# A change to a kernel

A Trainium2 kernel in raw Bass. Each change is traced through the code before it is run; then its result is given, and at the end why.

## The inputs

From the reference program:

~~~python
kernel_name = 'mk_conv_seq_d2_conv_nchw64_r2_2a6a9c'
~~~

The reference program's inputs, by name, type and shape:

~~~text
x: float32 [8, 32, 128, 128]
L0_conv_conv_w: float32 [72, 32]
L0_conv_bn_gamma: float32 [72]
L0_conv_bn_beta: float32 [72]
L0_conv_bn_mean: float32 [72]
L0_conv_bn_var: float32 [72]
L0_conv_lamb_l: float32 [32]
L0_conv_lamb_h: float32 [32]
L0_conv_inside_all: float32 [32, 1, 1]
L1_conv_w1: float32 [32, 32, 20, 20]
~~~

## The kernel

This version passes the check below. Parts that the changes do not touch are left out, as marked.

~~~python
from contextlib import ExitStack
import numpy as np
import concourse.bass as bass
from concourse import mybir
N, C, H = 8, 32, 128
MODES = 20
GROUPS, TAPS = 8, 9
J, Q, S = 4, 3, 2
SQ = S * Q
PLANE = SQ * MODES
HALFP = Q * MODES
HALF = 33
NW = 2 * HALF
NF = MODES + 1
TRIPLES = 12
BPAD = 32
REACH = 4
LOWER = 12
SLOTS = 12
EDGE = SLOTS - 1
LANES = MODES + 1
MAIN = EDGE * LANES
NTAB = MAIN + 9
FILTERS = GROUPS * TAPS
KROWS = 80
FREQ = ([2, 1, 0, 19, 18, 3, 4, 5, 15, 16, 17], [6, 7, 8, 12, 13, 14, 9, 10, 11, None, None])
FORWARD = ((2, -1), (5, 1), (0, 1), (6, 1))
MIRROR = ((2, 1), (10, -1), (5, -1), (8, -1))
DC_SLOT = 2
O_LT = 0
O_RU = O_LT + 2 * 64
O_BT = O_RU + 4 * 64
O_L = O_BT + N * N
O_EYE = O_L + 6 * 64
O_EX = O_EYE + 4 * C
O_TW = O_EX + J * PLANE
O_LH = O_TW + NW
O_TURN = O_LH + 3 * H
NC128 = O_TURN + S * Q * C
P_TAB = 0
P_OWN = 4 * NTAB
P_LH = P_OWN + 3 * C
P_BN = P_LH + 3 * C
NPAR = P_BN + 4
def frequency(s, j, q):
    a = min(Q * j + q, MODES // 2)
    return a if s == 0 else (MODES - a) % MODES
def column(s, b):
    return b if s == 0 else (MODES - b) % MODES
# ... lines 50 to 52 left out
def gaussian():
    k = np.exp(-0.5 * np.arange(-REACH, REACH + 1, dtype=np.float32) ** 2)
    return (k / k.sum()).astype(np.float64)
def blur_matrix(n):
    k = gaussian()
    m = np.zeros((n, n))
    for o in range(n):
        for i in range(2 * REACH + 1):
            m[o, min(max(o + i - REACH, 0), n - 1)] += k[i]
    return m
def constants():
# ... lines 64 to 70 left out
    for half in range(2):
# ... lines 72 to 76 left out
    lt = np.tile(lt.reshape(H // 2, 2 * 64), (2, 1))
    ru = np.zeros((2, H, 2, 32))
# ... lines 79 to 85 left out
    ru = ru.reshape(2, 4, 32, 64).transpose(0, 2, 1, 3).reshape(64, 4 * 64)
    ru = np.tile(ru, (2, 1))
    ls = np.zeros((2, 2, 32, 6, 2, 32 * 2))
    for half in range(2):
# ... lines 90 to 116 left out
    for half in range(2):
# ... lines 118 to 123 left out
        half, (at, step) = j // 2, FORWARD[j]
# ... lines 125 to 134 left out
    for half in range(2):
# ... lines 136 to 168 left out
    wide = np.zeros((128, NC128), np.float32)
    order = np.arange(C).reshape(C // 2, 2).T.reshape(-1)
    wide[:, O_LT:O_RU] = lt
    wide[:, O_RU:O_BT] = ru
    wide[:, O_BT:O_L] = blur_matrix(N).T.reshape(1, -1)
    wide[:, O_L:O_EYE] = lsum
    wide[:, O_EYE:O_EX] = eye
    wide[:, O_EX:O_TW] = ex
# ... lines 177 to 189 left out
def hartley_conv_kernel(nc, x, wide, narrow, conv_wt, mix_w, out):
    fp32 = mybir.dt.float32
    ALU = mybir.AluOpType
    ACT = mybir.ActivationFunctionType
    HC = C // 2
    RING = 3
    def view(ap, *dims):
        return bass.AP(tensor=ap.tensor, offset=ap.offset, ap=[ap.ap[0], *[list(d) for d in dims]])
    def from_(n, least):
        return not isinstance(n, int) or n >= least
    ctx = ExitStack()
    with ctx:
        def sb(name, shape):
            return ctx.enter_context(nc.sbuf_tensor(name, shape, fp32))
        def sem(name):
            return ctx.enter_context(nc.semaphore(name))
        x_ring = sb("x_ring", [128, RING, HC, 2, H])
        k_wide = sb("k_wide", [128, NC128])
        k_tab = sb("k_tab", [KROWS, NPAR])
        conv_sb = sb("conv_sb", [C, FILTERS])
        w_sb = sb("w_sb", [128, S * Q * MODES, C])
# ... lines 211 to 219 left out
        lf = sb("lf", [96, 1])
        warm = sb("warm", [KROWS, 1])
        kb = sb("kb", [KROWS, C])
        parts = sb("parts", [128, 2, 2, HALFP])
        spread = sb("spread", [128, N, PLANE])
        acc = sb("acc", [128, N, PLANE])
        idle = sb("idle", [128, 256])
        mixin = sb("mixin", [128, HALFP, J, 3, N])
        mixed = sb("mixed", [Q * C, N, S * J, BPAD])
        modes = sb("modes", [128, 2, (C + 2) * NF + 1])
        cols = sb("cols", [128, 2, TRIPLES, NW])
        rows = sb("rows", [128, 2, C // 2, 2, H])
        ps = ctx.enter_context(nc.psum_tensor("ps", [128, 8, 512], fp32))
        tables_in, turn_in, filter_in, sums_in, rest_in = map(
            sem, ("tables_in", "turn_in", "filter_in", "sums_in", "rest_in"))
        weights_in = [sem(f"weights_in{i}") for i in range(2)]
        x_in = [sem(f"x_in{i}") for i in range(2 * RING)]
        idle_ready, cleared = sem("idle_ready"), sem("cleared")
        s1_done, y_out, s2_done, spec_out = map(sem, ("s1_done", "y_out", "s2_done", "spec_out"))
        setup, root_done, logit_done, lf_done, kb_done, coef_done = map(
            sem, ("setup", "root_done", "logit_done", "lf_done", "kb_done", "coef_done"))
        edge_done, edges_out, prod_done, basis_done, basis_out, sums_done, parts_done = map(
            sem, ("edge_done", "edges_out", "prod_done", "basis_done", "basis_out", "sums_done", "parts_done"))
        spread_done, acc_done, last_share = map(sem, ("spread_done", "acc_done", "last_share"))
        zeroed, mixin_dve, mixin_act, mix_done, mixed_act, mixed_dve = map(
            sem, ("zeroed", "mixin_dve", "mixin_act", "mix_done", "mixed_act", "mixed_dve"))
        gaps_zero, turned, modes_act, modes_dve, t_done, cols_act, cols_dve = map(
            sem, ("gaps_zero", "turned", "modes_act", "modes_dve", "t_done", "cols_act", "cols_dve"))
        f_done, rows_act, rows_dve = map(sem, ("f_done", "rows_act", "rows_dve"))
        out_done = [sem(f"out_done{i}") for i in range(2)]
        B_Z, B_COEF, B_SMALL = 4, 6, 7
        AT_LOGIT, AT_BASIS, AT_SUM = 0, 16, 64
        B_T, B_F = 3, (5, 6, 7)
        B_TURN, B_MIX = 1, 5
        def const(offset, *dims):
            return view(k_wide[:, offset:offset + 1], *dims)
        block = ctx.enter_context(nc.Block())
        CHUNKS = [(s, r, 6 if s == 0 else 5) for s in range(3) for r in range(2)]
        PLACED = (1, 1, 2, 2, 3, 3)
        ROUND = 3
        @block.sync
        def _(sp):
            by_pair = x.rearrange("n (i e) (k r) w -> n (e k) i (r w)", e=2, r=2)
            def load(n, g):
                u = n % RING
                if n >= RING:
                    sp.wait_ge(s1_done, 2 * (n - RING) + g + 1)
                sp.dma_start(x_ring[:, u, 8 * g:8 * g + 8, :, :].rearrange("p i r w -> p i (r w)"),
                             by_pair[n, :, 8 * g:8 * g + 8, :]).then_inc(x_in[2 * u + g], 16)
            load(0, 0)
            sp.dma_start(k_wide[:, O_RU:O_BT], wide[:, O_RU:O_BT]).then_inc(turn_in, 16)
            load(0, 1)
            load(1, 0)
            sp.dma_start(k_tab[:, :], narrow).then_inc(filter_in, 16)
            sp.dma_start(conv_sb[:, :], conv_wt).then_inc(filter_in, 16)
            load(1, 1)
            sp.dma_start(k_wide[:, O_BT:O_TW], wide[:, O_BT:O_TW]).then_inc(sums_in, 16)
            load(2, 0)
            load(2, 1)
            part = S * Q * MODES // 2
            for n in range(3, N):
                for g in range(2):
                    load(n, g)
            for i in range(2):
                cut = slice(i * part, (i + 1) * part)
                sp.dma_start(w_sb[:, cut, :], mix_w[:, cut, :]).then_inc(weights_in[i], 16)
            sp.dma_start(k_wide[:, O_TW:], wide[:, O_TW:]).then_inc(rest_in, 16)
            to_pair = out.rearrange("n (k g) h w -> n k (g h w)", g=2).rearrange("n k (q e) -> n q k e", e=2 * H)
            def store(n, u):
                for s in range(3):
                    sp.wait_ge(rows_act, n * ROUND + PLACED[2 * s])
                    sp.wait_ge(rows_dve, n * ROUND + PLACED[2 * s])
                    pairs = to_pair[bass.ds(n, 1), :, s:HC:3, :].rearrange("a q k e -> q (a k) e")
                    sp.dma_start(pairs, rows[:, u, s:HC:3, :, :].rearrange("q k r w -> q k (r w)")
                                 ).then_inc(out_done[u], 16)
            for n in range(2):
                store(n, n)
            with sp.Fori(1, N // 2) as it:
                for u in range(2):
                    store(it * 2 + u, u)
            for u in range(2):
                sp.wait_ge(out_done[u], 48 * (N // 2))
        @block.tensor
        def _(pe):
            def keep_busy(count):
                for _ in range(count):
                    nc.tensor.matmul(ps[:, 0, 0:256], idle[:, 0:128], idle[:, :], start=True, stop=True)
# ... lines 307 to 320 left out
            def stage2(n, g):
                if n == 0 and g == 0:
                    pe.wait_ge(turn_in, 16)
                pe.wait_ge(y_out, 2 * n + g + 1)
                if n > 0 and g == 0:
                    pe.wait_ge(spec_out, n)
                for block_w in range(4):
                    for t in range(2):
                        rows_in = slice(64 * t, 64 * t + 64)
                        for half in range(2):
                            last = nc.tensor.matmul(
                                view(ps[64 * half:64 * half + 64, B_Z + t, 8 * g:8 * g + 1], (1, 8), (16, SLOTS)),
                                k_wide[rows_in, O_RU + 64 * block_w:O_RU + 64 * block_w + 64],
                                y_sb[rows_in, g, :, block_w, half * SLOTS:(half + 1) * SLOTS],
                                start=(block_w == 0), stop=(block_w == 3))
                last.then_inc(s2_done, 1)
            def logits(n):
                if n == 0:
                    pe.wait_ge(filter_in, 32)
                pe.wait_ge(spec_out, n + 1)
                if n > 0:
                    pe.wait_ge(parts_done, n)
                nc.tensor.matmul(ps[0:FILTERS, B_SMALL, AT_LOGIT:AT_LOGIT + 1], conv_sb[:, :],
                                 spec[0:C, n % 2, DC_SLOT, 0:1], start=True, stop=True).then_inc(logit_done, 1)
            def coefficients(n):
                pe.wait_ge(kb_done, n + 1)
                if n > 0:
                    pe.wait_ge(prod_done, n)
                for quad in range(4):
                    last = nc.tensor.matmul(ps[32 * quad:32 * quad + 32, B_COEF, 0:NTAB], kb[:, :],
                                            k_tab[:, P_TAB + quad * NTAB:P_TAB + (quad + 1) * NTAB],
                                            start=True, stop=True)
                last.then_inc(coef_done, 1)
            def edge_sums(n):
                if n == 0:
                    pe.wait_ge(sums_in, 16)
                pe.wait_ge(edges_out, n + 1)
                for k in range(3):
                    for side in range(2):
                        i = 3 * side + k
                        last = nc.tensor.matmul(ps[64 * side:64 * side + 64, B_SMALL, AT_BASIS:AT_BASIS + C],
                                                const(O_L + 64 * i, (1, 64)), edges_t[:, i, :],
                                                start=(k == 0), stop=(k == 2))
                last.then_inc(basis_done, 1)
            def mode_sums(n):
                pe.wait_ge(prod_done, n + 1)
                pe.wait_ge(basis_out, n + 1)
                u = n % 2
                def out_at(j, lo, hi):
                    return ps[32 * j:32 * j + 32, B_SMALL, AT_SUM + lo:AT_SUM + hi]
                def plus_minus(half, sign):
                    return const(O_EYE + (half * 2 + sign) * C, (1, C))
                for j in range(J):
                    at, step = FORWARD[j]
                    nc.tensor.matmul(out_at(j, 0, PLANE), plus_minus(j // 2, 0),
                                     view(prod[:, u, at, 0:1], (0, 2), (step * LANES, Q), (1, MODES)),
                                     start=True, stop=False)
                for pl in range(2):
                    for j in range(J):
                        at, step = MIRROR[j]
                        nc.tensor.matmul(out_at(j, pl * HALFP, (pl + 1) * HALFP), plus_minus(j // 2, 1 - pl),
                                         view(prod[:, u, at, MODES:MODES + 1], (step * LANES, Q), (-1, MODES)),
                                         start=False, stop=False)
                for j in range(J):
                    last = nc.tensor.matmul(out_at(j, 0, PLANE), basis[:, :], const(O_EX + j * PLANE, (1, PLANE)),
                                            start=False, stop=True)
                last.then_inc(sums_done, 1)
            pe.wait_ge(idle_ready, 1)
            keep_busy(6)
# ... lines 390 to 401 left out
                stage2(n, 0)
                if n > 0:
                    coefficients(n - 1)
            stage2(N - 1, 1)
            edge_sums(N - 2)
            mode_sums(N - 2)
            logits(N - 1)
            keep_busy(2)
            coefficients(N - 1)
            keep_busy(3)
            edge_sums(N - 1)
            mode_sums(N - 1)
            pe.wait_ge(rest_in, 16)
            keep_busy(8)
            for half in weights_in:
                pe.wait_ge(half, 16)
            pe.wait_ge(mixin_dve, 1)
            pe.wait_ge(mixin_act, 1)
            for b in range(MODES):
                for q in range(Q):
                    at = (b % 8) * 2 * J * N
                    for s in range(S):
                        last = nc.tensor.matmul(
                            view(ps[q * C:(q + 1) * C, B_MIX + b // 8, at:at + 1], (1, 2 * J * N)),
                            w_sb[:, (s * Q + q) * MODES + b, :],
                            mixin[:, q * MODES + b, :, 1 - s:3 - s, :], start=(s == 0), stop=(s == 1))
                if b % 8 == 7 or b == MODES - 1:
                    last.then_inc(mix_done, 1)
            def turn(n):
                if from_(n, 1):
                    pe.wait_ge(modes_act, n)
                    pe.wait_ge(modes_dve, n)
                for s in range(S):
                    for j in range(J):
                        here = [q for q in range(Q) if (Q * j + q <= MODES // 2 if s == 0
                                                        else 0 < Q * j + q < MODES // 2)]
                        a = Q * j + here[0] if s == 0 else MODES - (Q * j + here[-1])
                        first = here[0] if s == 0 else Q - 1 - here[-1]
                        size = len(here) * C
                        for quad in range(4):
                            to = a + quad % 2
                            bank, slot = (0, to) if to < LOWER else (1, to - LOWER)
                            last = nc.tensor.matmul(
                                ps[32 * quad:32 * quad + 32, B_TURN + bank, slot * C:slot * C + size],
                                mixed[:, n, s * J + j, :],
                                k_wide[0:Q * C, O_TURN + (s * Q + first) * C:O_TURN + (s * Q + first) * C + size],
                                start=True, stop=True)
                last.then_inc(turned, 1)
            def await_modes(n):
                pe.wait_ge(modes_act, n + 1)
                pe.wait_ge(modes_dve, n + 1)
                if from_(n, 1):
                    pe.wait_ge(cols_act, n)
                    pe.wait_ge(cols_dve, n)
            def to_columns(n, u):
                for t in range(TRIPLES):
                    first = t // 6 * HC + t % 6 * 3
                    for half in (slice(0, 64), slice(64, 128)):
                        last = nc.tensor.matmul(ps[half, B_T + t // 6, (t % 6) * NW:(t % 6 + 1) * NW],
                                                modes[half, u, first * NF:first * NF + 64],
                                                k_wide[half, O_TW:O_TW + NW], start=True, stop=True)
                    if t in (5, TRIPLES - 1):
                        last.then_inc(t_done, 1)
            def to_rows(n, u, part, next_columns=False):
                if part == 0:
                    pe.wait_ge(cols_act, n + 1)
                    pe.wait_ge(cols_dve, n + 1)
                for k in range(3 * part, 3 * part + 3):
                    s, r, nt = CHUNKS[k]
                    if k >= 3:
                        pe.wait_ge(rows_dve if k % 2 == 0 else rows_act, n * ROUND + PLACED[k - 3])
                    elif from_(n, 1):
                        pe.wait_ge(rows_dve if k % 2 == 0 else rows_act, (n - 1) * ROUND + PLACED[k + 3])
                    if k == 2 and next_columns:
                        await_modes(n + 1)
                    for g in range(2):
                        last = nc.tensor.matmul(ps[64 * g:64 * g + 64, B_F[k % 3], 0:nt * NW],
                                                const(O_LH + s * H + r * H // 2, (1, H // 2)),
                                                cols[:, u, 6 * g:6 * g + nt, :], start=True, stop=True)
                    last.then_inc(f_done, 1)
            keep_busy(2)
            pe.wait_ge(gaps_zero, 1)
            pe.wait_ge(mixed_dve, 1)
            pe.wait_ge(mixed_act, 1)
            turn(0)
            keep_busy(2)
            await_modes(0)
            to_columns(0, 0)
            turn(1)
            for n in range(N):
                to_rows(n, n % 2, 0, next_columns=n + 1 < N)
                if n + 1 < N:
                    to_columns(n + 1, (n + 1) % 2)
                if n + 2 < N:
                    turn(n + 2)
                to_rows(n, n % 2, 1)
        def place_modes(copy, bank, u):
            lo, size = (0, LOWER) if bank == 0 else (LOWER, NF - LOWER)
            return copy(view(modes[:, u, lo:lo + 1], (NF, C), (1, size)),
                        view(ps[:, B_TURN + bank, 0:1], (1, C), (C, size)))
        def place_rows(copy, k, u):
            s, r, nt = CHUNKS[k]
            return copy(view(rows[:, u, s, r, 0:1], (3 * 2 * H, nt), (H - HALF, 2), (1, HALF)),
                        view(ps[:, B_F[k % 3], 0:1], (NW, nt), (HALF, 2), (1, HALF)))
        def unmix(copy, bank):
            b0, nb = bank * 8, min(8, MODES - bank * 8)
            copy(view(mixed[:, 0, 0, b0:b0 + 1], (BPAD, J), (S * J * BPAD, N), (1, nb)),
                 view(ps[0:Q * C, B_MIX + bank, 0:1], (2 * N, J), (1, N), (2 * J * N, nb)))
            skip = 0
            if bank == 0:
                skip = 1
                copy(view(mixed[:, 0, J, 0:1], (BPAD, J), (S * J * BPAD, N)),
                     view(ps[0:Q * C, B_MIX, N:N + 1], (2 * N, J), (1, N)))
            first, at = MODES - b0 - skip, N + skip * 2 * J * N
            return copy(view(mixed[:, 0, J, first:first + 1], (BPAD, J), (S * J * BPAD, N), (-1, nb - skip)),
                        view(ps[0:Q * C, B_MIX + bank, at:at + 1], (2 * N, J), (1, N), (2 * J * N, nb - skip)))
        def place_parts(copy, j):
            part = slice(C * j, C * j + C)
            return copy(view(mixin[part, 0, j, 0, 0:1], (N, 2), (J * 3 * N, Q * MODES), (1, N)),
                        view(acc[part, 0, 0:1], (Q * MODES, 2), (1, Q * MODES), (PLANE, N)))
        def place_minus_odd(j):
            part = slice(C * j, C * j + C)
            return nc.scalar.mul(view(mixin[part, 0, j, 2, 0:1], (J * 3 * N, Q * MODES), (1, N)),
                                 view(acc[part, 0, 0:1], (1, Q * MODES), (PLANE, N)), -1.0)
        @block.scalar
        def _(act):
            act.dma_start(k_wide[:, O_LT:O_RU], wide[:, O_LT:O_RU]).then_inc(tables_in, 16)
            def filters(n):
                act.wait_ge(logit_done, n + 1)
                nc.scalar.activation(lf[0:FILTERS, :], ps[0:FILTERS, B_SMALL, AT_LOGIT:AT_LOGIT + 1], ACT.Tanh,
                                     bias=bn[0:FILTERS, 5:6], scale=bn[0:FILTERS, 4:5]).then_inc(lf_done, 1)
                act.wait_ge(lf_done, n + 1)
                if n > 0:
                    act.wait_ge(coef_done, n)
                nc.scalar.mul(kb[:, :], gmask[:, :], lf[0:KROWS, :]).then_inc(kb_done, 1)
            def keep_basis(n):
                act.wait_ge(basis_done, n + 1)
                if n > 0:
                    act.wait_ge(sums_done, n)
                nc.scalar.copy(basis[:, :], ps[:, B_SMALL, AT_BASIS:AT_BASIS + C]).then_inc(basis_out, 1)
            def keep_parts(n):
                act.wait_ge(sums_done, n + 1)
                if n > 1:
                    act.wait_ge(acc_done, n - 1)
                nc.scalar.copy(view(parts[:, n % 2, 0, 0:1], (1, PLANE)),
                               ps[:, B_SMALL, AT_SUM:AT_SUM + PLANE]).then_inc(parts_done, 1)
            act.wait_ge(setup, 1)
            nc.scalar.activation(bn[:, 1:2], bn[:, 0:1], ACT.Sqrt).then_inc(root_done, 1)
            act.wait_ge(root_done, 1)
            nc.scalar.activation(warm[:, :], bn[:, 1:2], ACT.Tanh)
            act.wait_ge(setup, 4)
            for n in range(N):
                if n > 0:
                    keep_basis(n - 1)
                    keep_parts(n - 1)
                filters(n)
            keep_basis(N - 1)
            keep_parts(N - 1)
            act.wait_ge(last_share, 1)
            act.wait_ge(zeroed, 2)
            for j in range(J):
                last = place_minus_odd(j)
            last.then_inc(mixin_act, 1)
            act.wait_ge(mix_done, 1)
            unmix(nc.scalar.copy, 0)
            act.wait_ge(mix_done, 3)
            unmix(nc.scalar.copy, 2).then_inc(mixed_act, 1)
            def modes_step(n, u):
                act.wait_ge(turned, n + 1)
                if from_(n, 2):
                    act.wait_ge(t_done, n * 2 - 2)
                place_modes(nc.scalar.copy, 0, u).then_inc(modes_act, 1)
            def cols_step(n, u):
                act.wait_ge(t_done, n * 2 + 1)
                nc.scalar.copy(cols[:, u, 0:6, :], ps[:, B_T, 0:6 * NW]).then_inc(cols_act, 1)
            def rows_step(n, u, it, chunks):
                if from_(it, 1) and chunks[0] < 3:
                    act.wait_ge(out_done[u], it * 48)
                for k in chunks:
                    act.wait_ge(f_done, n * 6 + k + 1)
                    place_rows(nc.scalar.copy, k, u).then_inc(
                        rows_act, 1)
            def write_step(n, u, it):
                rows_step(n, u, it, (0, 2))
                cols_step(n + 1, 1 - u)
                modes_step(n + 2, u)
                rows_step(n, u, it, (4,))
            modes_step(0, 0)
            cols_step(0, 0)
            modes_step(1, 1)
            for n in (0, 1):
                write_step(n, n, 0)
            with act.Fori(1, N // 2 - 1) as it:
                for u in range(2):
                    write_step(it * 2 + u, u, it)
# ... lines 597 to 601 left out
        def _(dve):
            tt = nc.vector.tensor_tensor
            nc.vector.memset(idle[:, :], 0.5).then_inc(idle_ready, 1)
            nc.vector.memset(lf[:, :], 1.0)
            nc.vector.memset(edges[:, :, :], 0.0).then_inc(cleared, 1)
            def turn_rows(n, g):
                dve.wait_ge(s1_done, 2 * n + g + 1)
                if n > 0:
                    dve.wait_ge(s2_done, 2 * (n - 1) + g + 1)
                nc.vector.transpose(view(y_sb[:, g, 0, 0, 0:1], (1, 1024)),
                                    view(ps[:, 2 * g, 0:1], (1, 1024))).then_inc(y_out, 1)
            def turn_columns(n):
                dve.wait_ge(s2_done, 2 * n + 2)
                if n > 1:
                    dve.wait_ge(prod_done, n - 1)
                nc.vector.transpose(view(spec[:, n % 2, 0, 0:1], (1, SLOTS * 32)),
                                    view(ps[:, B_Z, 0:1], (16, SLOTS), (512, 2), (1, 16))).then_inc(spec_out, 1)
            def products(n):
                u = n % 2
                dve.wait_ge(coef_done, n + 1)
                dve.wait_ge(spec_out, n + 1)
                if n > 0:
                    dve.wait_ge(edges_out, n)
                else:
                    dve.wait_ge(cleared, 1)
                tt(edges[:, 0:3, 0:LANES + 2], view(spec[:, u, EDGE, 0:1], (0, 3), (1, LANES + 2)),
                   view(ps[:, B_COEF, MAIN:MAIN + 1], (1, 3), (0, LANES + 2)), ALU.mult)
                tt(view(edges[:, 3, 0:1], (32, 3), (EDGE, 2), (1, EDGE)),
                   view(spec[:, u, 0, LANES:LANES + 1], (0, 3), (1, 2), (32, EDGE)),
                   view(ps[:, B_COEF, MAIN + 3:MAIN + 4], (1, 3), (3, 2), (0, EDGE)), ALU.mult).then_inc(edge_done, 1)
                dve.wait_ge(edge_done, n + 1)
                if n > 0:
                    dve.wait_ge(basis_done, n)
                nc.vector.transpose(view(edges_t[:, 0, 0:1], (1, 6 * 32)),
                                    view(edges[:, 0, 0:1], (1, 6 * 32))).then_inc(edges_out, 1)
                if n > 1:
                    dve.wait_ge(sums_done, n - 1)
                tt(prod[:, u, :, :], spec[:, u, 0:EDGE, 0:LANES],
                   view(ps[:, B_COEF, 0:1], (LANES, EDGE), (1, LANES)), ALU.mult).then_inc(prod_done, 1)
            turn_rows(0, 0)
            turn_rows(0, 1)
            dve.wait_ge(filter_in, 32)
            def bn_at(i):
                return k_tab[:, P_BN + i:P_BN + i + 1]
            def row_of(i):
                return k_tab[:, P_LH + i * C:P_LH + (i + 1) * C]
            def own(i):
                return k_tab[:, P_OWN + i * C:P_OWN + (i + 1) * C]
            nc.vector.tensor_scalar(bn[:, 0:1], bn_at(3), 1e-5, None, ALU.add).then_inc(setup, 1)
            nc.vector.scalar_tensor_tensor(gain[:, 0, :], row_of(2), 1.0, row_of(0), op0=ALU.add, op1=ALU.mult)
            tt(gain[:, 1, :], row_of(2), row_of(0), ALU.mult)
            nc.vector.scalar_tensor_tensor(gain[:, 2, :], row_of(1), 1.0, own(1), op0=ALU.add,
                                           op1=ALU.mult).then_inc(setup, 1)
            dve.wait_ge(setup, 2)
            tt(gain[:, 0, :], gain[:, 0, :], own(0), ALU.mult)
            tt(gain[:, 1, :], gain[:, 1, :], own(2), ALU.mult)
            dve.wait_ge(root_done, 1)
            nc.vector.reciprocal(bn[:, 2:3], bn[:, 1:2]).then_inc(setup, 1)
            dve.wait_ge(setup, 3)
            tt(bn[:, 3:4], bn[:, 2:3], bn_at(0), ALU.mult)
            tt(gmask[:, :], gain[:, 0, :], gain[:, 1, :], ALU.add).then_inc(cleared, 1)
            dve.wait_ge(cleared, 2)
            tt(gmask[:, :], gmask[:, :], gain[:, 2, :], ALU.add)
            nc.vector.tensor_scalar(bn[:, 4:5], bn[:, 3:4], 1.0 / (H * H), None, ALU.mult)
            tt(bn[:, 0:1], bn[:, 3:4], bn_at(2), ALU.mult).then_inc(cleared, 1)
            dve.wait_ge(cleared, 3)
            tt(bn[:, 5:6], bn_at(1), bn[:, 0:1], ALU.subtract).then_inc(setup, 1)
            for n in range(1, N):
                turn_rows(n, 0)
                turn_columns(n - 1)
                turn_rows(n, 1)
                products(n - 1)
            turn_columns(N - 1)
            products(N - 1)
            dve.wait_ge(acc_done, N - 1)
            dve.wait_ge(parts_done, N)
            share = blur_matrix(N)[:, N - 1]
            for k in np.flatnonzero(share):
                last = nc.vector.scalar_tensor_tensor(
                    acc[:, int(k), :], view(parts[:, 1, 0, 0:1], (1, PLANE)), float(share[k]), acc[:, int(k), :],
                    op0=ALU.mult, op1=ALU.add)
            last.then_inc(last_share, 1)
            dve.wait_ge(last_share, 1)
            dve.wait_ge(zeroed, 2)
            for j in range(J):
                last = place_parts(nc.vector.tensor_copy, j)
            last.then_inc(mixin_dve, 1)
            for quad in range(4):
                bank, slot = (1, NF - 1 - LOWER) if quad % 2 == 0 else (0, 0)
                last = nc.vector.memset(ps[32 * quad:32 * quad + 32, B_TURN + bank, slot * C:slot * C + C], 0.0)
            last.then_inc(gaps_zero, 1)
            dve.wait_ge(mix_done, 2)
            unmix(nc.vector.tensor_copy, 1).then_inc(mixed_dve, 1)
            def modes_step(n, u):
                dve.wait_ge(turned, n + 1)
                if from_(n, 2):
                    dve.wait_ge(t_done, n * 2 - 2)
                place_modes(nc.vector.tensor_copy, 1, u).then_inc(modes_dve, 1)
            def cols_step(n, u):
                dve.wait_ge(t_done, n * 2 + 2)
                nc.vector.tensor_copy(cols[:, u, 6:TRIPLES, :],
                                      ps[:, B_T + 1, 0:(TRIPLES - 6) * NW]).then_inc(cols_dve, 1)
            def rows_step(n, u, it, chunks):
                if from_(it, 1) and chunks[0] < 3:
                    dve.wait_ge(out_done[u], it * 48)
                for k in chunks:
                    dve.wait_ge(f_done, n * 6 + k + 1)
                    place_rows(nc.vector.tensor_copy, k, u).then_inc(
                        rows_dve, 1)
            def write_step(n, u, it):
                rows_step(n, u, it, (1,))
                cols_step(n + 1, 1 - u)
                modes_step(n + 2, u)
                rows_step(n, u, it, (3, 5))
            modes_step(0, 0)
            cols_step(0, 0)
            modes_step(1, 1)
            for n in (0, 1):
                write_step(n, n, 0)
            with dve.Fori(1, N // 2 - 1) as it:
                for u in range(2):
                    write_step(it * 2 + u, u, it)
            rows_step(N - 2, 0, N // 2 - 1, (1,))
            cols_step(N - 1, 1)
            rows_step(N - 2, 0, N // 2 - 1, (3, 5))
            rows_step(N - 1, 1, N // 2 - 1, (1, 3, 5))
        @block.gpsimd
        def _(pool):
            tt = nc.gpsimd.tensor_tensor
            nc.gpsimd.memset(mixin[:, :, :, :, :], 0.0)
            nc.gpsimd.memset(mixed[:, :, :, :], 0.0).then_inc(zeroed, 1)
            nc.gpsimd.memset(modes[:, :, :], 0.0)
            nc.gpsimd.memset(rows[:, :, :, :, :], 0.0).then_inc(zeroed, 1)
            pool.wait_ge(sums_in, 16)
            def spread_step(n):
                pool.wait_ge(parts_done, n + 1)
                lo = max(n - REACH, 0)
                src = view(parts[:, n % 2, 0, 0:1], (0, N - lo), (1, PLANE))
                weight = const(O_BT + n * N + lo, (1, N - lo), (0, PLANE))
                if n == 0:
                    tt(acc[:, :, :], src, weight, ALU.mult).then_inc(acc_done, 1)
                    return
                pool.wait_ge(acc_done, n)
                tt(spread[:, lo:, :], src, weight, ALU.mult).then_inc(spread_done, 1)
                pool.wait_ge(spread_done, n)
                tt(acc[:, lo:, :], acc[:, lo:, :], spread[:, lo:, :], ALU.add).then_inc(acc_done, 1)
            for n in range(N - 1):
                spread_step(n)
def kernel(**inputs):
    import concourse.bacc as bacc
    from concourse.bass_utils import run_bass_kernel_spmd
    wide, narrow = constants()
# ... lines 754 to 760 left out
    def per_channel(a):
        return np.broadcast_to(np.asarray(a).reshape(C)[order], (KROWS, C))
# ... lines 763 to 776 left out
    args = [nc.dram_tensor(k, a.shape, mybir.dt.from_np(a.dtype), kind="ExternalInput").ap()
            for k, a in arrays.items()]
    out = nc.dram_tensor("out", (N, C, H, H), mybir.dt.float32, kind="ExternalOutput").ap()
# ... lines 780 to 783 left out
~~~

## The check

Each version is built for the chip and then run in the instruction-level simulator with its race detector on. The run must end, and the outputs must be finite and agree with the reference within bounds. A version can fail by a data race, a semaphore race, a deadlock, NaN or inf, wrong values, a read of memory that it has not written, or a refusal by the build. The simulator fills memory that was never written with NaN and refuses most reads of bytes that still belong to an earlier tile.

## Change 1, to the kernel above

~~~diff
--- before.py
+++ after.py
@@ -29,8 +29,7 @@
 DC_SLOT = 2
 O_LT = 0
 O_RU = O_LT + 2 * 64
-O_BT = O_RU + 4 * 64
-O_L = O_BT + N * N
+O_L = O_RU + 4 * 64
 O_EYE = O_L + 6 * 64
 O_EX = O_EYE + 4 * C
 O_TW = O_EX + J * PLANE
@@ -169,8 +168,7 @@
     wide = np.zeros((128, NC128), np.float32)
     order = np.arange(C).reshape(C // 2, 2).T.reshape(-1)
     wide[:, O_LT:O_RU] = lt
-    wide[:, O_RU:O_BT] = ru
-    wide[:, O_BT:O_L] = blur_matrix(N).T.reshape(1, -1)
+    wide[:, O_RU:O_L] = ru
     wide[:, O_L:O_EYE] = lsum
     wide[:, O_EYE:O_EX] = eye
     wide[:, O_EX:O_TW] = ex
@@ -193,6 +191,11 @@
     ACT = mybir.ActivationFunctionType
     HC = C // 2
     RING = 3
+    EARLY = 6
+    PASS = (EARLY, N - EARLY)
+    HB = MODES // 2
+    weight = blur_matrix(N)
+    blurred_at = np.cumsum(np.count_nonzero(weight, axis=1)).tolist()
     def view(ap, *dims):
         return bass.AP(tensor=ap.tensor, offset=ap.offset, ap=[ap.ap[0], *[list(d) for d in dims]])
     def from_(n, least):
@@ -220,11 +223,10 @@
         lf = sb("lf", [96, 1])
         warm = sb("warm", [KROWS, 1])
         kb = sb("kb", [KROWS, C])
-        parts = sb("parts", [128, 2, 2, HALFP])
-        spread = sb("spread", [128, N, PLANE])
-        acc = sb("acc", [128, N, PLANE])
+        parts = sb("parts", [128, 2, 3, HALFP])
         idle = sb("idle", [128, 256])
-        mixin = sb("mixin", [128, HALFP, J, 3, N])
+        mixin = [sb(f"mixin{i}", [128, HALFP, J, 3, size]) for i, size in enumerate(PASS)]
+        raw = sb("raw", [Q * C, N, S * J, MODES])
         mixed = sb("mixed", [Q * C, N, S * J, BPAD])
         modes = sb("modes", [128, 2, (C + 2) * NF + 1])
         cols = sb("cols", [128, 2, TRIPLES, NW])
@@ -240,17 +242,16 @@
             sem, ("setup", "root_done", "logit_done", "lf_done", "kb_done", "coef_done"))
         edge_done, edges_out, prod_done, basis_done, basis_out, sums_done, parts_done = map(
             sem, ("edge_done", "edges_out", "prod_done", "basis_done", "basis_out", "sums_done", "parts_done"))
-        spread_done, acc_done, last_share = map(sem, ("spread_done", "acc_done", "last_share"))
-        zeroed, mixin_dve, mixin_act, mix_done, mixed_act, mixed_dve = map(
-            sem, ("zeroed", "mixin_dve", "mixin_act", "mix_done", "mixed_act", "mixed_dve"))
+        zeroed, placed, placed_act, placed_dve, mix_done, raw_act, raw_dve, blur_step = map(
+            sem, ("zeroed", "placed", "placed_act", "placed_dve", "mix_done", "raw_act", "raw_dve", "blur_step"))
         gaps_zero, turned, modes_act, modes_dve, t_done, cols_act, cols_dve = map(
             sem, ("gaps_zero", "turned", "modes_act", "modes_dve", "t_done", "cols_act", "cols_dve"))
         f_done, rows_act, rows_dve = map(sem, ("f_done", "rows_act", "rows_dve"))
         out_done = [sem(f"out_done{i}") for i in range(2)]
         B_Z, B_COEF, B_SMALL = 4, 6, 7
         AT_LOGIT, AT_BASIS, AT_SUM = 0, 16, 64
-        B_T, B_F = 3, (5, 6, 7)
-        B_TURN, B_MIX = 1, 5
+        B_T, B_F = 4, (0, 1, 6)
+        B_TURN, B_MIX = 2, (0, 7)
         def const(offset, *dims):
             return view(k_wide[:, offset:offset + 1], *dims)
         block = ctx.enter_context(nc.Block())
@@ -267,13 +268,13 @@
                 sp.dma_start(x_ring[:, u, 8 * g:8 * g + 8, :, :].rearrange("p i r w -> p i (r w)"),
                              by_pair[n, :, 8 * g:8 * g + 8, :]).then_inc(x_in[2 * u + g], 16)
             load(0, 0)
-            sp.dma_start(k_wide[:, O_RU:O_BT], wide[:, O_RU:O_BT]).then_inc(turn_in, 16)
+            sp.dma_start(k_wide[:, O_RU:O_L], wide[:, O_RU:O_L]).then_inc(turn_in, 16)
             load(0, 1)
             load(1, 0)
             sp.dma_start(k_tab[:, :], narrow).then_inc(filter_in, 16)
             sp.dma_start(conv_sb[:, :], conv_wt).then_inc(filter_in, 16)
             load(1, 1)
-            sp.dma_start(k_wide[:, O_BT:O_TW], wide[:, O_BT:O_TW]).then_inc(sums_in, 16)
+            sp.dma_start(k_wide[:, O_L:O_TW], wide[:, O_L:O_TW]).then_inc(sums_in, 16)
             load(2, 0)
             load(2, 1)
             part = S * Q * MODES // 2
@@ -402,33 +403,24 @@
                 stage2(n, 0)
                 if n > 0:
                     coefficients(n - 1)
-            stage2(N - 1, 1)
-            edge_sums(N - 2)
-            mode_sums(N - 2)
-            logits(N - 1)
-            keep_busy(2)
-            coefficients(N - 1)
-            keep_busy(3)
-            edge_sums(N - 1)
-            mode_sums(N - 1)
-            pe.wait_ge(rest_in, 16)
-            keep_busy(8)
-            for half in weights_in:
-                pe.wait_ge(half, 16)
-            pe.wait_ge(mixin_dve, 1)
-            pe.wait_ge(mixin_act, 1)
-            for b in range(MODES):
-                for q in range(Q):
-                    at = (b % 8) * 2 * J * N
-                    for s in range(S):
-                        last = nc.tensor.matmul(
-                            view(ps[q * C:(q + 1) * C, B_MIX + b // 8, at:at + 1], (1, 2 * J * N)),
-                            w_sb[:, (s * Q + q) * MODES + b, :],
-                            mixin[:, q * MODES + b, :, 1 - s:3 - s, :], start=(s == 0), stop=(s == 1))
-                if b % 8 == 7 or b == MODES - 1:
-                    last.then_inc(mix_done, 1)
+            def mix(i):
+                size, at = PASS[i], 2 * J * PASS[i]
+                for b in range(MODES):
+                    bank, slot = (b // HB, b % HB) if i == 0 else (0, b)
+                    for q in range(Q):
+                        for s in range(S):
+                            last = nc.tensor.matmul(
+                                view(ps[q * C:(q + 1) * C, B_MIX[i] + bank, slot * at:slot * at + 1], (1, at)),
+                                w_sb[:, (s * Q + q) * MODES + b, :],
+                                mixin[i][:, q * MODES + b, :, 1 - s:3 - s, :], start=(s == 0), stop=(s == 1))
+                    if b % HB == HB - 1:
+                        last.then_inc(mix_done, 1)
             def turn(n):
-                if from_(n, 1):
+                pe.wait_ge(blur_step, blurred_at[n])
+                if n == 0:
+                    pe.wait_ge(rest_in, 16)
+                    pe.wait_ge(gaps_zero, 1)
+                else:
                     pe.wait_ge(modes_act, n)
                     pe.wait_ge(modes_dve, n)
                 for s in range(S):
@@ -462,7 +454,7 @@
                                                 k_wide[half, O_TW:O_TW + NW], start=True, stop=True)
                     if t in (5, TRIPLES - 1):
                         last.then_inc(t_done, 1)
-            def to_rows(n, u, part, next_columns=False):
+            def to_rows(n, u, part):
                 if part == 0:
                     pe.wait_ge(cols_act, n + 1)
                     pe.wait_ge(cols_dve, n + 1)
@@ -472,25 +464,45 @@
                         pe.wait_ge(rows_dve if k % 2 == 0 else rows_act, n * ROUND + PLACED[k - 3])
                     elif from_(n, 1):
                         pe.wait_ge(rows_dve if k % 2 == 0 else rows_act, (n - 1) * ROUND + PLACED[k + 3])
-                    if k == 2 and next_columns:
-                        await_modes(n + 1)
                     for g in range(2):
                         last = nc.tensor.matmul(ps[64 * g:64 * g + 64, B_F[k % 3], 0:nt * NW],
                                                 const(O_LH + s * H + r * H // 2, (1, H // 2)),
                                                 cols[:, u, 6 * g:6 * g + nt, :], start=True, stop=True)
                     last.then_inc(f_done, 1)
-            keep_busy(2)
-            pe.wait_ge(gaps_zero, 1)
-            pe.wait_ge(mixed_dve, 1)
-            pe.wait_ge(mixed_act, 1)
+            for half in weights_in:
+                pe.wait_ge(half, 16)
+            pe.wait_ge(y_out, 2 * N - 1)
+            pe.wait_ge(placed, EARLY)
+            mix(0)
+            stage2(N - 1, 1)
+            edge_sums(N - 2)
+            mode_sums(N - 2)
+            logits(N - 1)
             turn(0)
-            keep_busy(2)
+            coefficients(N - 1)
+            edge_sums(N - 1)
             await_modes(0)
             to_columns(0, 0)
+            mode_sums(N - 1)
             turn(1)
-            for n in range(N):
-                to_rows(n, n % 2, 0, next_columns=n + 1 < N)
+            to_rows(0, 0, 0)
+            await_modes(1)
+            to_columns(1, 1)
+            pe.wait_ge(placed, N - 1)
+            pe.wait_ge(placed_act, 1)
+            pe.wait_ge(placed_dve, 1)
+            mix(1)
+            to_rows(0, 0, 1)
+            to_rows(1, 1, 0)
+            turn(2)
+            to_rows(1, 1, 1)
+            await_modes(2)
+            to_columns(2, 0)
+            turn(3)
+            for n in range(2, N):
+                to_rows(n, n % 2, 0)
                 if n + 1 < N:
+                    await_modes(n + 1)
                     to_columns(n + 1, (n + 1) % 2)
                 if n + 2 < N:
                     turn(n + 2)
@@ -503,26 +515,18 @@
             s, r, nt = CHUNKS[k]
             return copy(view(rows[:, u, s, r, 0:1], (3 * 2 * H, nt), (H - HALF, 2), (1, HALF)),
                         view(ps[:, B_F[k % 3], 0:1], (NW, nt), (HALF, 2), (1, HALF)))
-        def unmix(copy, bank):
-            b0, nb = bank * 8, min(8, MODES - bank * 8)
-            copy(view(mixed[:, 0, 0, b0:b0 + 1], (BPAD, J), (S * J * BPAD, N), (1, nb)),
-                 view(ps[0:Q * C, B_MIX + bank, 0:1], (2 * N, J), (1, N), (2 * J * N, nb)))
-            skip = 0
-            if bank == 0:
-                skip = 1
-                copy(view(mixed[:, 0, J, 0:1], (BPAD, J), (S * J * BPAD, N)),
-                     view(ps[0:Q * C, B_MIX, N:N + 1], (2 * N, J), (1, N)))
-            first, at = MODES - b0 - skip, N + skip * 2 * J * N
-            return copy(view(mixed[:, 0, J, first:first + 1], (BPAD, J), (S * J * BPAD, N), (-1, nb - skip)),
-                        view(ps[0:Q * C, B_MIX + bank, at:at + 1], (2 * N, J), (1, N), (2 * J * N, nb - skip)))
-        def place_parts(copy, j):
+        def unmix(copy, i, s, b0, nb):
+            size, at = PASS[i], 2 * J * PASS[i]
+            bank, slot = (b0 // HB, b0 % HB) if i == 0 else (0, b0)
+            to, step = (b0, 1) if s == 0 else ((MODES - b0) % MODES, -1)
+            return copy(view(raw[:, i * EARLY, s * J, to:to + 1], (MODES, J), (S * J * MODES, size), (step, nb)),
+                        view(ps[0:Q * C, B_MIX[i] + bank, slot * at + s * size:slot * at + s * size + 1],
+                             (2 * size, J), (1, size), (at, nb)))
+        def place_parts(copy, n, j):
+            i, at = (0, n) if n < EARLY else (1, n - EARLY)
             part = slice(C * j, C * j + C)
-            return copy(view(mixin[part, 0, j, 0, 0:1], (N, 2), (J * 3 * N, Q * MODES), (1, N)),
-                        view(acc[part, 0, 0:1], (Q * MODES, 2), (1, Q * MODES), (PLANE, N)))
-        def place_minus_odd(j):
-            part = slice(C * j, C * j + C)
-            return nc.scalar.mul(view(mixin[part, 0, j, 2, 0:1], (J * 3 * N, Q * MODES), (1, N)),
-                                 view(acc[part, 0, 0:1], (1, Q * MODES), (PLANE, N)), -1.0)
+            return copy(view(mixin[i][part, 0, j, 0, at:at + 1], (PASS[i], 3), (J * 3 * PASS[i], HALFP)),
+                        parts[part, n % 2, :, :])
         @block.scalar
         def _(act):
             act.dma_start(k_wide[:, O_LT:O_RU], wide[:, O_LT:O_RU]).then_inc(tables_in, 16)
@@ -542,30 +546,26 @@
             def keep_parts(n):
                 act.wait_ge(sums_done, n + 1)
                 if n > 1:
-                    act.wait_ge(acc_done, n - 1)
+                    act.wait_ge(placed, n - 1)
                 nc.scalar.copy(view(parts[:, n % 2, 0, 0:1], (1, PLANE)),
-                               ps[:, B_SMALL, AT_SUM:AT_SUM + PLANE]).then_inc(parts_done, 1)
+                               ps[:, B_SMALL, AT_SUM:AT_SUM + PLANE])
+                nc.scalar.mul(parts[:, n % 2, 2, :], ps[:, B_SMALL, AT_SUM:AT_SUM + HALFP],
+                              -1.0).then_inc(parts_done, 1)
             act.wait_ge(setup, 1)
             nc.scalar.activation(bn[:, 1:2], bn[:, 0:1], ACT.Sqrt).then_inc(root_done, 1)
             act.wait_ge(root_done, 1)
             nc.scalar.activation(warm[:, :], bn[:, 1:2], ACT.Tanh)
             act.wait_ge(setup, 4)
             for n in range(N):
+                if n == N - 1:
+                    act.wait_ge(mix_done, 1)
+                    unmix(nc.scalar.copy, 0, 0, 0, HB)
+                    unmix(nc.scalar.copy, 0, 1, 0, 1)
+                    unmix(nc.scalar.copy, 0, 1, 1, HB - 1).then_inc(raw_act, 1)
                 if n > 0:
                     keep_basis(n - 1)
                     keep_parts(n - 1)
                 filters(n)
-            keep_basis(N - 1)
-            keep_parts(N - 1)
-            act.wait_ge(last_share, 1)
-            act.wait_ge(zeroed, 2)
-            for j in range(J):
-                last = place_minus_odd(j)
-            last.then_inc(mixin_act, 1)
-            act.wait_ge(mix_done, 1)
-            unmix(nc.scalar.copy, 0)
-            act.wait_ge(mix_done, 3)
-            unmix(nc.scalar.copy, 2).then_inc(mixed_act, 1)
             def modes_step(n, u):
                 act.wait_ge(turned, n + 1)
                 if from_(n, 2):
@@ -587,10 +587,21 @@
                 modes_step(n + 2, u)
                 rows_step(n, u, it, (4,))
             modes_step(0, 0)
+            keep_basis(N - 1)
             cols_step(0, 0)
+            keep_parts(N - 1)
+            act.wait_ge(parts_done, N)
+            place_parts(nc.scalar.copy, N - 1, 0)
+            place_parts(nc.scalar.copy, N - 1, 1).then_inc(placed_act, 1)
             modes_step(1, 1)
-            for n in (0, 1):
-                write_step(n, n, 0)
+            rows_step(0, 0, 0, (0, 2))
+            cols_step(1, 1)
+            rows_step(0, 0, 0, (4,))
+            rows_step(1, 1, 0, (0, 2))
+            modes_step(2, 0)
+            rows_step(1, 1, 0, (4,))
+            cols_step(2, 0)
+            modes_step(3, 1)
             with act.Fori(1, N // 2 - 1) as it:
                 for u in range(2):
                     write_step(it * 2 + u, u, it)
@@ -671,27 +682,20 @@
                 turn_columns(n - 1)
                 turn_rows(n, 1)
                 products(n - 1)
-            turn_columns(N - 1)
-            products(N - 1)
-            dve.wait_ge(acc_done, N - 1)
-            dve.wait_ge(parts_done, N)
-            share = blur_matrix(N)[:, N - 1]
-            for k in np.flatnonzero(share):
-                last = nc.vector.scalar_tensor_tensor(
-                    acc[:, int(k), :], view(parts[:, 1, 0, 0:1], (1, PLANE)), float(share[k]), acc[:, int(k), :],
-                    op0=ALU.mult, op1=ALU.add)
-            last.then_inc(last_share, 1)
-            dve.wait_ge(last_share, 1)
-            dve.wait_ge(zeroed, 2)
-            for j in range(J):
-                last = place_parts(nc.vector.tensor_copy, j)
-            last.then_inc(mixin_dve, 1)
-            for quad in range(4):
-                bank, slot = (1, NF - 1 - LOWER) if quad % 2 == 0 else (0, 0)
-                last = nc.vector.memset(ps[32 * quad:32 * quad + 32, B_TURN + bank, slot * C:slot * C + C], 0.0)
-            last.then_inc(gaps_zero, 1)
-            dve.wait_ge(mix_done, 2)
-            unmix(nc.vector.tensor_copy, 1).then_inc(mixed_dve, 1)
+            steps = [0]
+            def blur(n, images):
+                for k in images:
+                    share = float(weight[n, k])
+                    if share == 0:
+                        continue
+                    to, of = mixed[:, n, :, 0:MODES], raw[:, k, :, :]
+                    if k == max(n - REACH, 0):
+                        last = nc.vector.tensor_scalar(to, of, share, None, ALU.mult)
+                    else:
+                        dve.wait_ge(blur_step, steps[0])
+                        last = nc.vector.scalar_tensor_tensor(to, of, share, to, op0=ALU.mult, op1=ALU.add)
+                    steps[0] += 1
+                    last.then_inc(blur_step, 1)
             def modes_step(n, u):
                 dve.wait_ge(turned, n + 1)
                 if from_(n, 2):
@@ -708,45 +712,67 @@
                     dve.wait_ge(f_done, n * 6 + k + 1)
                     place_rows(nc.vector.tensor_copy, k, u).then_inc(
                         rows_dve, 1)
-            def write_step(n, u, it):
-                rows_step(n, u, it, (1,))
-                cols_step(n + 1, 1 - u)
-                modes_step(n + 2, u)
-                rows_step(n, u, it, (3, 5))
+            for quad in range(4):
+                bank, slot = (1, NF - 1 - LOWER) if quad % 2 == 0 else (0, 0)
+                last = nc.vector.memset(ps[32 * quad:32 * quad + 32, B_TURN + bank, slot * C:slot * C + C], 0.0)
+            last.then_inc(gaps_zero, 1)
+            dve.wait_ge(mix_done, 2)
+            unmix(nc.vector.tensor_copy, 0, 0, HB, HB)
+            unmix(nc.vector.tensor_copy, 0, 1, HB, HB).then_inc(raw_dve, 1)
+            turn_columns(N - 1)
+            dve.wait_ge(zeroed, 2)
+            dve.wait_ge(raw_act, 1)
+            dve.wait_ge(raw_dve, 1)
+            early, late = range(EARLY), range(EARLY, N)
+            blur(0, early)
             modes_step(0, 0)
+            products(N - 1)
+            blur(1, early)
             cols_step(0, 0)
+            dve.wait_ge(parts_done, N)
+            place_parts(nc.vector.tensor_copy, N - 1, 2)
+            place_parts(nc.vector.tensor_copy, N - 1, 3).then_inc(placed_dve, 1)
             modes_step(1, 1)
-            for n in (0, 1):
-                write_step(n, n, 0)
-            with dve.Fori(1, N // 2 - 1) as it:
-                for u in range(2):
-                    write_step(it * 2 + u, u, it)
-            rows_step(N - 2, 0, N // 2 - 1, (1,))
-            cols_step(N - 1, 1)
-            rows_step(N - 2, 0, N // 2 - 1, (3, 5))
-            rows_step(N - 1, 1, N // 2 - 1, (1, 3, 5))
+            rows_step(0, 0, 0, (1,))
+            cols_step(1, 1)
+            blur(2, early)
+            dve.wait_ge(mix_done, 4)
+            unmix(nc.vector.tensor_copy, 1, 0, 0, MODES)
+            unmix(nc.vector.tensor_copy, 1, 1, 0, 1)
+            unmix(nc.vector.tensor_copy, 1, 1, 1, MODES - 1).then_inc(raw_dve, 1)
+            dve.wait_ge(raw_dve, 2)
+            blur(2, late)
+            rows_step(0, 0, 0, (3, 5))
+            rows_step(1, 1, 0, (1,))
+            modes_step(2, 0)
+            blur(3, range(N))
+            rows_step(1, 1, 0, (3, 5))
+            cols_step(2, 0)
+            modes_step(3, 1)
+            blur(4, range(N))
+            for n in range(2, N):
+                rows_step(n, n % 2, n // 2, (1,))
+                if n + 1 < N:
+                    cols_step(n + 1, (n + 1) % 2)
+                if n + 2 < N:
+                    modes_step(n + 2, n % 2)
+                rows_step(n, n % 2, n // 2, (3,))
+                if n + 3 < N:
+                    blur(n + 3, range(N))
+                rows_step(n, n % 2, n // 2, (5,))
         @block.gpsimd
         def _(pool):
-            tt = nc.gpsimd.tensor_tensor
-            nc.gpsimd.memset(mixin[:, :, :, :, :], 0.0)
+            for tile in mixin:
+                nc.gpsimd.memset(tile[:, :, :, :, :], 0.0)
             nc.gpsimd.memset(mixed[:, :, :, :], 0.0).then_inc(zeroed, 1)
             nc.gpsimd.memset(modes[:, :, :], 0.0)
             nc.gpsimd.memset(rows[:, :, :, :, :], 0.0).then_inc(zeroed, 1)
-            pool.wait_ge(sums_in, 16)
-            def spread_step(n):
+            pool.wait_ge(zeroed, 2)
+            for n in range(N - 1):
                 pool.wait_ge(parts_done, n + 1)
-                lo = max(n - REACH, 0)
-                src = view(parts[:, n % 2, 0, 0:1], (0, N - lo), (1, PLANE))
-                weight = const(O_BT + n * N + lo, (1, N - lo), (0, PLANE))
-                if n == 0:
-                    tt(acc[:, :, :], src, weight, ALU.mult).then_inc(acc_done, 1)
-                    return
-                pool.wait_ge(acc_done, n)
-                tt(spread[:, lo:, :], src, weight, ALU.mult).then_inc(spread_done, 1)
-                pool.wait_ge(spread_done, n)
-                tt(acc[:, lo:, :], acc[:, lo:, :], spread[:, lo:, :], ALU.add).then_inc(acc_done, 1)
-            for n in range(N - 1):
-                spread_step(n)
+                for j in range(J):
+                    last = place_parts(nc.gpsimd.tensor_copy, n, j)
+                last.then_inc(placed, 1)
 def kernel(**inputs):
     import concourse.bacc as bacc
     from concourse.bass_utils import run_bass_kernel_spmd
~~~

### Trace

1. Hunks in order.
- `O_BT` is dropped, and `wide` loses its blur table.
- `EARLY=6`, `PASS=(6,2)`, `HB=10`, `weight` and `blurred_at` are added.
- `parts` gains a third plane, `spread` and `acc` go, `mixin` becomes two tiles, and `raw` [96,8,8,20] is new.
- The semaphores `placed`, `placed_act`, `placed_dve`, `raw_act`, `raw_dve` and `blur_step` replace the acc and mixed ones.
- Banks become T=4,5; F=0,1,6; TURN=2,3; MIX=0,1 then 7.
- PE gets `mix(i)`, new waits in `turn`, `await_modes` outside `to_rows`, and an interleaved tail.
- `unmix` and `place_parts` are rewritten.
- ACT, DVE and Pool schedules are rearranged, and the DVE loop is unrolled.

2. Algebra. The old code did `acc[k] += blur[k,n]*parts[n]` and then mixed. Now each image is mixed and `mixed[n] += weight[n,k]*raw[k]`. Mixing is linear, so the results agree. Slot 2 was minus plane 0 and is now `mul(... AT_SUM:AT_SUM+HALFP, -1.0)`, the same plane. `parts[part, n%2, :, :]` is 3x60, and its destination is `(PASS[i],3),(J*3*PASS[i],60)`, which matches. The off-diagonal j blocks are zero from Pool's memset.

3. Does a mix fit its banks? Pass 0 has at=48 and 10 slots, so 480 columns in each of banks 0 and 1. Pass 1 has at=16 and 20 slots, so 320 columns in bank 7. Each s=0/s=1 pair closes before the next `start`, so clearing the bank's bits does not hurt finished sums.

4. Does `raw` get every element? For s=0, ACT writes 0..9 and DVE 10..19. For s=1, ACT writes 0 and then b=1..9 to 19..11; DVE writes b=10..19 to 10..1. Pass 1 writes 0..19, then 0, then 19..1, at images 6 and 7. That covers everything and stays in bounds.

5. Blur counts. Nonzeros per row are 5,6,7,8,8,7,6,5, so `blurred_at`=5,11,18,26,34,41,47,52. blur(0, early) uses k=0..4 and reaches 5. blur(1) uses 0..5 and reaches 11. blur(2, early) makes 6 steps and late adds k=6, giving 18. Rows 0..4 start at k=0, row 5 at 1, row 7 at 3; all equal `max(n-REACH,0)`, so the first term overwrites. Each later term waits `blur_step, steps[0]`, which covers the in-place read after write.

6. Banks 0 and 1 at mix(0). Their last reader is turn_rows(7,0), giving y_out 15, and `wait_ge(y_out, 2*N-1)` is 15. The body of stage1 is left out, but turn_rows shows g=0 in banks 0,1 and g=1 in 2,3. ACT reads bank 0 after mix_done 1 while PE fills bank 1; DVE reads bank 1 after 2. to_rows(0) overwrites 0 and 1 only after turn(0), whose blur_step 5 follows raw_act and raw_dve. Closed.

7. Banks 2 and 3. DVE's gap memset follows its own turn_rows(7,1), which waited s1_done 16, so no stage1 write is pending. turn(0) waits gaps_zero and comes after stage2(7,1), which needs y_out 16.

8. Banks 4, 5 and 6. to_columns(0) waits modes_dve 1, and DVE issues turn_columns(7) before modes_step(0). DVE is strict FIFO by the Trainium skill's TensorE page, and logits(7) also waited spec_out 8. Bank 6 is written by to_rows(0) k=2 after mode_sums(7) waited prod_done 8, so products(7) has read it.

9. Bank 7. mode_sums(7) waits basis_out 8. mix(1) waits placed 7, placed_act 1 and placed_dve 1; both of the latter follow parts_done 8, after both PSUM reads of keep_parts(7). DVE unmixes after mix_done 4, and nobody writes bank 7 afterwards.

10. The two reads in keep_parts carry one increment, on the `mul`. ScalarE is strict FIFO, so the copy is complete by then. For n=7 it waits placed 6, so image 5 in slot 1 has been read; for n=6 placed 5 covers image 4.

11. Could last-image placement race? Pool may place image 6 at index 0 of `mixin[1]` while ACT and DVE write index 1. Bytes differ. The memsets are covered: ACT waited placed 6 (Pool waited zeroed 2 before that), DVE waited zeroed 2. Pool's four copies have only the last increment; the skill's GPSIMD page says completion needs all eight cores, and each core takes instructions in turn, so the earlier shares are in.

12. ACT's `zeroed` wait is gone. Who clears `modes` and `rows` before ACT writes? modes_step(0) needs turned 1, then blur_step 5, and DVE waited zeroed 2 before blurring. Closed transitively. `mixed` columns 20..31 likewise.

13. Deadlock through the seam. PE's mix(0) needs placed 6, from keep_parts(5), which ACT does at n=6. ACT at n=7 waits mix_done 1, and nothing before mix(0) needs ACT's n=7 work: coefficients(6) uses filters(6). The loop head is left out, but the old tail began at stage2(7,1), edge_sums(6), so mode_sums(5) is inside it. Next, logits(7) needs spec_out 8: DVE passes mix_done 2 and does turn_columns(7). turn(0) needs blur(0). DVE modes_step(0) then products(7) needs coefficients(7), after turn(0); ACT filters(7) precedes its modes_step(0). edge_sums(7) needs edges_out 8; to_columns(0); ACT keep_basis(7), cols_step(0); mode_sums(7); keep_parts(7). No cycle.

14. Images 0 to 2. turn(1) needs 11: met. to_rows(0,part 0) gives f_done 3; to_columns(1) gives t_done 4, which DVE's cols_step(1) takes before mix_done 4. mix(1) needs DVE's placement, issued earlier. to_rows(0,part 1) waits rows_act 1, rows_dve 1, rows_act 2: met. to_rows(1) waits rows_dve 2, rows_act 3, rows_dve 3: DVE does `(3, 5)` of image 0 after blur(2, late). turn(2) needs 18, met. to_rows(1,part 1) waits 4,4,5: met. turn(3) needs 26 after blur(3).

15. Steady state. n=2: turn(4) needs 34, done before the loop. n=3: turn(5) needs 41, blurred at DVE n=2. n=5: turn(7) needs 52, blurred at n=4. DVE `rows_step(n, n%2, n//2, (1,))` waits out_done 48, 96, 144, matching three stores each. ACT's Fori covers images 2..5; its tail is left out and untouched. to_columns(n+1) follows await_modes(n+1), which covers both modes and cols reads.

16. Cols and modes reuse. cols_step(2,0) waits t_done 5 and 6, after to_rows(0) on in-order PE. modes_step(2,0) waits t_done 2. Both hold.

17. Operands and space. Pool touches only SBUF; blur has both tensors at partition 0. Space falls: 7680 bytes of acc/spread go, while raw adds 5120 and parts 480. w_sb is awaited before mix(0), O_TURN through rest_in.

18. No fault was found. The riskiest access is mix(1) into bank 7 amid the last small sums, closed by `pe.wait_ge(placed_act, 1)` and `pe.wait_ge(placed_dve, 1)`. The forecast is a pass, with residual risk in the left-out loop head.

Verdict before the run: it passes the check (chance of passing: 88 in 100).

### Result

The version passed the check. It also gave the right result on a Trainium2 chip.

## Why change 1 passed

A near version failed with a data race:

~~~text
PsumBankConflict: PSUM bank conflict (core 0): Activation READ(ps) and the earlier DVE READ(ps) both use PSUM bank 7, partitions 0-31, and nothing orders them: the earlier instruction is DVE instruction #106 and engine Activation is only synchronized with DVE instructions through #96.
Prior Instruction I-2255 : DVE TensorCopy out=[dt.float32@raw_set+1059:[[1280, 96], [20, 4], [160, 2], [-1, 19]]] in=[dt.float32@ps_set+3602:[[4096, 96], [4, 4], [1, 2], [16, 19]]]  update:S[raw_dve]++1
[cut]
~~~

From that version to this one (the hunks that bear on the fault; 5 others are left out):

~~~diff
--- before.py
+++ after.py
@@ -596,6 +597,4 @@
             rows_step(0, 0, 0, (0, 2))
             cols_step(1, 1)
-            act.wait_ge(mix_done, 4)
-            unmix(nc.scalar.copy, 1, 0, 0, MODES).then_inc(raw_act, 1)
             rows_step(0, 0, 0, (4,))
             rows_step(1, 1, 0, (0, 2))
@@ -743,7 +738,7 @@
             blur(2, early)
             dve.wait_ge(mix_done, 4)
+            unmix(nc.vector.tensor_copy, 1, 0, 0, MODES)
             unmix(nc.vector.tensor_copy, 1, 1, 0, 1)
             unmix(nc.vector.tensor_copy, 1, 1, 1, MODES - 1).then_inc(raw_dve, 1)
-            dve.wait_ge(raw_act, 2)
             dve.wait_ge(raw_dve, 2)
             blur(2, late)
~~~

Mix 1 puts all its results in one bank: for `i == 1`, `unmix` takes `bank, slot = (0, b0)`, with `B_MIX` 7. Mix 0 can be shared between engines because its halves lie in banks 0 and 1, and ACT takes one while DVE takes the other.

The near version also shared mix 1. ACT ran `unmix(nc.scalar.copy, 1, 0, 0, MODES)` and DVE ran the two s=1 copies, both behind only `wait_ge(mix_done, 4)`. The printed DVE instruction is `unmix(nc.vector.tensor_copy, 1, 1, 1, MODES - 1)`: its input offset 3602 is 7*512 + 16 + 2, and its output offset 1059 is 960 + 80 + 19. The ACT party is likely the s=0 copy; the cut message does not print it. DVE's `wait_ge(raw_act, 2)` came after its own reads, so it ordered nothing there.

The PSUM page of the Trainium skill gives the rule: two engines on one bank and quadrant collide, two reads included. The message applies it.

This version issues all three copies on DVE. ACT's last bank 7 reads, in `keep_parts(N - 1)`, come before `placed_act` 1, which PE awaits before `mix(1)`, and DVE awaits `mix_done` 4.

The trace in hindsight. The forecast was right. Step 9 decides it: ACT's reads in `keep_parts(7)` precede `placed_act` 1, then `mix(1)`, then `mix_done` 4 and the DVE copies. It closed with "nobody writes bank 7 afterwards", though the near version failed on a second reader; it did not ask for one. The order of ACT work in the printed diff supplies that answer. Recounted and right: `blurred_at` 5 to 52, mix widths 480 and 320, `raw` coverage. Steps 6, 13 and 15 leaned on left-out lines (stage1's banks, the PE loop head, ACT's tail). The check's pass settles the residual doubt over the loop head for the simulator, and the chip run gave the right result.

To carry over. When the copies out of a PSUM result are shared between ScalarE and VectorE, check that each engine has its own bank or quadrant, or that a semaphore orders them; two reads of one bank and quadrant also collide.
